# A change to a kernel

A Trainium2 kernel in raw Bass. Each change is traced through the code before it is run; then its result is given, and at the end why.

## The inputs

The reference program's inputs, by name, type and shape:

~~~text
x: float32 [2, 192, 64, 64]
L0_conv_w_qkv: float32 [576, 192]
L0_conv_b_qkv: float32 [576]
L0_conv_w_dw: float32 [576, 1, 3, 3]
L0_conv_b_dw: float32 [576]
L0_conv_w_proj: float32 [192, 192]
L0_conv_b_proj: float32 [192]
L0_conv_temperature: float32 [4, 1, 1]
L1_conv_ln_w: float32 [192]
L1_conv_ln_b: float32 [192]
L1_conv_Wq: float32 [192, 192]
L1_conv_Wk: float32 [192, 192]
L1_conv_Wv: float32 [192, 192]
L1_conv_w1: float32 [1]
L1_conv_w2: float32 [1]
~~~

## The kernel

This version passes the check below. Parts that the changes do not touch are left out, as marked.

~~~python
from contextlib import ExitStack
import concourse.bass as bass
from concourse import mybir
F32 = mybir.dt.float32
F16 = mybir.dt.float16
F32R = mybir.dt.float32r
ALU = mybir.AluOpType
ACT = mybir.ActivationFunctionType
AX_X = mybir.AxisListType.X
B, C, HH, WW = 2, 192, 64, 64
N = HH * WW
HEADS, HD = 4, 48
CT, CP = 2, 96
P = 128
HALF = 64
KR = HALF + HD
CH = 512
NCH = N // CH
KT = N // P
NB = 1024
NBL = N // NB
ROWS = CH // WW
TAPS = 9
# ... lines 24 to 31 left out
PR = 4
PAIRS = B * HEADS // 2
CONV_OPS = 2 * TAPS
SUM_M = 32
USE_FIRST = 8 + 2 + 8 + 8
USE_EVEN = 8 + 2
USE_ODD = 8 + 2 + 8 + 8
USE_PAIR = USE_EVEN + USE_ODD
GAIN = 64.0
FARTHEST = 14.0
SPAN = 8192.0
REACH = 8
class Uses:
    def __init__(self, base):
        self.base, self.n = base, 0
# ... lines 47 to 53 stand in the diff
        def psum(name, shape):
# ... lines 55 to 60 stand in the diff
        vec = sb("vec", [P, TILES_PAIR, TAPS + 2])
# ... lines 62 to 69 left out
        mhalf = sb("mhalf", [P, 2, KT])
# ... lines 71 to 80 left out
        prob = sb("prob", [P, PR, NB])
        vt = sb("vt", [P, 2, KT, HALF])
        group = sb("gn_group", [CP, CP])
        stats = sb("gn_stats", [CP, CT, NCH, 6])
        mv = sb("gn_mv", [CP, CT, 2])
        mean = sb("gn_mean", [CP, CT])
# ... lines 87 to 105 left out
        ident = sb("ident", [P, P])
# ... lines 107 to 114 left out
        ps_s = psum("ps_s", [P, 2, NB])
        ps_a = psum("ps_a", [P, 2, CH])
        ps_h = psum("ps_h", [P, 2, CH])
        z_in = [sem(f"z_in{i}") for i in range(ZS)]
        w_in = [sem(f"w_in{i}") for i in range(TILES_PAIR)]
        const_in = sem("const_in")
        help_full = sem("help_full")
        help_free = sem("help_free")
        conv_op = sem("conv_op")
# ... lines 124 to 127 left out
        powed = sem("powed")
        norm_op = sem("norm_op")
# ... lines 130 to 132 left out
        lo_done = sem("lo_done")
        split_in = [sem(f"split_in{i}") for i in range(2)]
        cur_set = sem("cur_set")
        scores = sem("scores")
        exped = sem("exped")
        pv_done = sem("pv_done")
# ... lines 139 to 165 left out
        diag_set = sem("diag_set")
# ... lines 167 to 172 stand in the diff
        with nc.Block() as block:
            @block.sync
            def _(sp):
# ... lines 176 to 280 left out
                for c in range(4):
                    cols = slice(c * NB, (c + 1) * NB)
                    half = slice(c * CH, (c + 1) * CH)
                    sp.wait_ge(unit_op, 2 * c + 2)
                    for r in range(2, 4):
                        sp.dma_start(k_b[r * REST:r * REST + TAIL, 0, cols], hi[HALF + REST:KR, c % 2, :]).then_inc(split_in[c % 2], 16)
                    sp.wait_ge(lo_done, c + 1)
                    for dst, src in ((k_a[HD:2 * HD], lo[HALF:KR]), (q_a[2 * HD:P], lo[0:REST])):
                        sp.dma_start(dst[:, 0, cols], src[:, c % 2, :]).then_inc(split_in[c % 2], 16)
                    for r in range(4):
                        sp.dma_start(q_b[r * REST:r * REST + TAIL, 0, half], lo[REST:HD, c % 2, (r % 2) * CH:(r % 2 + 1) * CH]
# ... lines 292 to 297 stand in the diff
                        sp.wait_ge(conv_op, CONV_OPS * (3 * i + 2))
# ... lines 299 to 310 left out
                    split_out(1, g + 1, 2 * STEPS * g + 1)
                    denominators(g, 2)
                    store_block(g, 2)
# ... lines 314 to 319 stand in the diff
                        load_z(range(4, 8), 3 * i + 3, nxt, base + 1)
# ... lines 321 to 340 left out
            def _(pool):
# ... lines 342 to 367 left out
                pool.tensor_tensor(root[:, :], root[:, :], half_t[:, :], ALU.pow).then_inc(rooted, 1)
                def pair(i, last):
                    prepare(2 * i + 1, 3 * i + 3)
                    if not last:
                        prepare(2 * i + 2, 3 * i + 4)
# ... lines 373 to 388 stand in the diff
                    act.wait_ge(help_full, n + 1)
                    if conv_needed:
                        act.wait_ge(conv_op, conv_needed)
                    rows = slice(1 + c * ROWS, 1 + (c + 1) * ROWS)
                    act.activation(pad[:, rows, 1:WW + 1], ps_h[0:KR, n % 2, :].rearrange("p (r c) -> p r c", c=WW),
                                   ACT.Identity, bias=vec[0:KR, slot, 0:1]).then_inc(help_free, 1)
# ... lines 395 to 487 left out
                head(0, 0)
# ... lines 489 to 495 stand in the diff
                    n, bank = use
# ... lines 497 to 503 left out
                def project(slot, tile, c, use):
                    n, bank = use
                    helper_free(n)
                    pe.wait_ge(z_in[c % ZS], 16 * (2 * (tile - 2) + c // ZS + 1))
                    for t in range(CT):
                        ins = pe.matmul(ps_h[0:KR, bank, :], w[:, slot, t, 0:KR], z[:, c % ZS, t, :],
                                        start=(t == 0), stop=(t == CT - 1))
                    ins.then_inc(help_full, 1)
# ... lines 512 to 582 left out
                def head(slot, g, base, prep, pairs_moved=None, last=False):
                    uses = Uses(base)
                    def weigh(a):
                        j, m = a // KT, a % KT
                        pe.wait_ge(exped, STEPS * g + a + 3)
                        if m == 0:
                            pe.wait_ge(acc_free, NBL * g + j + 1)
                        for h in range(2):
                            ins = pe.matmul(ps_a[h * HALF:(h + 1) * HALF, j % 2, :], vt[:, slot, m, :],
                                            prob[:, a % PR, h * CH:(h + 1) * CH], start=(m == 0), stop=(m == KT - 1))
                        ins.then_inc(pv_done, 1)
                    for a in range(0, STEPS, 2):
                        if a + 2 < STEPS:
                            score(slot, g, a + 2)
                        elif not last:
                            score(1 - slot, g + 1, 0)
                        if a == 0:
                            pe.wait_ge(help_free, base)
                            if pairs_moved is not None:
                                pe.wait_ge(vt_moved, pairs_moved)
                        weigh(a)
                        weigh(a + 1)
                        for n in (a, a + 1):
                            j, m = n // KT, n % KT
                            prep(j, m, uses)
                def even(i):
                    def prep(j, m, uses):
                        if j == 0 and m in range(3, 19, 2):
                            if m == 3:
                                pe.wait_ge(w_in[2], 48 * (i + 1))
                            project(2, 3 * i + 2, (m - 3) // 2, uses.next())
# ... lines 614 to 621 stand in the diff
                            if m == 3:
                                pe.wait_ge(w_in[0], 48 * (i + 2))
                            project(0, 3 * i + 3, (m - 3) // 2, uses.next())
# ... lines 625 to 635 left out
                pe.wait_ge(help_free, USE_FIRST)
                score(0, 0, 0)
                with pe.Fori(0, PAIRS - 1) as i:
                    even(i)
# ... lines 640 to 645 stand in the diff
                    dve.wait_ge(help_full, n + 1)
# ... lines 647 to 652 left out
                def conv(slot, dst, tiles, n_free, first=0, end=CONV_OPS):
                    dve.wait_ge(help_free, n_free)
                    for op in range(first, end):
# ... lines 656 to 658 left out
                        src = pad[:, r0 + dy:r0 + dy + HH // 2, dx:dx + WW]
# ... lines 660 to 835 left out
                def even(i):
# ... lines 837 to 854 left out
                    dve.wait_ge(pv_done, STEPS * g + 1)
                    dve.wait_ge(help_free, uses.base)
# ... lines 857 to 862 stand in the diff
                    if not last:
# ... lines 864 to 870 left out
                    if not last:
# ... lines 872 to 878 left out
                        v_uses = uses.base + uses.n
# ... lines 880 to 885 stand in the diff
                        conv(1, vv, 3 * i + 4, v_uses, 4, 7)
# ... lines 887 to 890 left out
                        split(g + 1, (3,))
# ... lines 892 to 910 stand in the diff
        def psum(name, shape):
            return ctx.enter_context(nc.psum_tensor(name, shape, F32))
        def sem(name):
            return ctx.enter_context(nc.semaphore(name))
        QB = 1024
        NQ = N // QB
# ... lines 917 to 920 left out
        USE = PRO + RB * NQ
        MX, CO = NQ + 3, 4
        KC = KT // NQ
# ... lines 924 to 929 stand in the diff
        vb = sb("vb", [P, N])
# ... lines 931 to 952 stand in the diff
        o_vb = vb[0:CP, :].rearrange("p (s t n) -> p s t n", s=NQ, t=CT)
        o_neg = neg[0:CP, :, :].rearrange("p s (t n) -> p s t n", t=CT)
        nbias = sb("nbias", [P, 2, NQ])
        nbmin = sb("nbmin", [P, 2])
        sums = sb("sums", [P, 2, NQ])
        fac = sb("fac", [P, 2, NQ])
        part = sb("part", [P, NQ])
        total = sb("total", [P, 1])
        coef = sb("coef", [P, 2, NQ])
# ... lines 962 to 999 stand in the diff
        s_free = sem("s_free")
# ... lines 1001 to 1007 stand in the diff
# ... lines 1008 to 1021 left out
# ... lines 1022 to 1029 stand in the diff
        relued = [sem(f"relued1_{i}") for i in range(NQ)]
        exped = [sem(f"exped1_{i}") for i in range(NQ)]
        squared = [sem(f"squared1_{i}") for i in range(NQ)]
        c_op = sem("c_op")
        p_made = [sem(f"p_made1_{i}") for i in range(NQ)]
        t_full = sem("t_full")
# ... lines 1036 to 1067 stand in the diff
                        sp.dma_start(res_dram[b, :, cols].rearrange("(t p) n -> p t n", p=CP), xg[:, :, cols]).then_inc(res_out, 16)
# ... lines 1069 to 1140 left out
                for b in range(B):
# ... lines 1142 to 1155 stand in the diff
                        pool.tensor_tensor(xs[:, c % 2, 1, :, :], g[:, :, c * CH:(c + 1) * CH],
                                           xs[:, c % 2, 0, :, :], ALU.subtract).then_inc(xl_made, 1)
# ... lines 1158 to 1178 left out
                    for t in range(RB + 1):
# ... lines 1180 to 1187 stand in the diff
                        if c >= 2:
                            act.wait_ge(var_full, NCH * b + c - 1)
                        act.activation(sq_buf[:, c % 2, :, :], g[:, :, c * CH:(c + 1) * CH], ACT.Square).then_inc(sq_made, 1)
# ... lines 1191 to 1338 left out
                    slot(RB - 1, 1, b + 1 < B)
# ... lines 1340 to 1383 stand in the diff
                    def mean_of(c):
# ... lines 1385 to 1399 left out
                    def q_and_v(c):
# ... lines 1401 to 1412 left out
                        ins.then_inc(s_full, 1)
                    mean_of(0)
                    for i in range(NCH + 1):
                        if i < NCH:
# ... lines 1417 to 1424 stand in the diff
                        c, h = u // 2, u % 2
# ... lines 1426 to 1481 left out
                    more = b + 1 < B
                    slot(RB - 1, 1, 0, False, ahead={6: (0,)} if more else {})
                    slot(RB, 0, 0, False, ahead={0: (1, 2, 3), 4: (4, 5), 6: (6, 7)} if more else {})
# ... lines 1485 to 1563 stand in the diff
                                                       op0=ALU.add, op1=ALU.add)
                    ins.then_inc(s_free, 1)
                    dve.wait_ge(s_free, b * PRO + 2 + c + 1)
                    for t in range(CT):
                        ins = dve.bn_stats(stats[:, t, c, :], xg[:, t, cols])
                    ins.then_inc(stat, 1)
                    dve.wait_ge(stat, (STAT + NCH) * b + c + 1)
                for b in range(B):
                    n = [NCH]
                    st = [(STAT + NCH) * b + NCH]
                    def full():
                        n[0] += 1
                        dve.wait_ge(s_full, b * USE + n[0])
                        return (n[0] - 1) % 2
                    def stat_step(ins):
# ... lines 1579 to 1602 stand in the diff
                    dve.scalar_tensor_tensor(out=gst[:, 3, :], in0=gst[:, 4, :], scalar=1.5, in1=gst[:, 3, :],
                                             op0=ALU.add, op1=ALU.mult).then_inc(g_ready, 1)
# ... lines 1605 to 1748 left out
def build(nc, a, out):
    consts = {k: a[k] for k in ("group", "mean", "ident", "ones_blk")}
    z_dram = nc.dram_tensor("z_scratch", [B, C, N], F32, kind="Internal").ap()
    ss_dram = nc.dram_tensor("ss_scratch", [2, N], F32, kind="Internal").ap()
# ... lines 1753 to 1766 stand in the diff
    import concourse.bacc as bacc
# ... lines 1768 to 1778 left out
    w_qkv = by_tile(L0_conv_w_qkv).reshape(12, 2, HD, CT, CP).transpose(0, 4, 3, 1, 2)
    vecs = np.concatenate([by_tile(L0_conv_b_qkv), by_tile(L0_conv_w_dw), by_tile(L0_conv_b_dw)], axis=3)
    temperature = np.asarray(L0_conv_temperature).reshape(1, HEADS)
# ... lines 1782 to 1811 left out
~~~

## The check

Each version is built for the chip and then run in the instruction-level simulator with its race detector on. The run must end, and the outputs must be finite and agree with the reference within bounds. A version can fail by a data race, a semaphore race, a deadlock, NaN or inf, wrong values, a read of memory that it has not written, or a refusal by the build. The simulator fills memory that was never written with NaN and refuses most reads of bytes that still belong to an earlier tile.

## Change 1, to the kernel above

~~~diff
--- before.py
+++ after.py
@@ -47,7 +47,18 @@
     def next(self):
         self.n += 1
         return self.base + self.n - 1, (self.n - 1) % 2
-def layer0(nc, x, z_dram, w_qkv, vecs, temperature, consts, ss_dram, rn_dram, den_dram, o_dram):
+def ahead_buffers(make):
+    return {
+        "wp": make("wp", [CP, CT, C]), "wq": make("wq", [CP, CT, C]), "wk": make("wk", [CP, CT, C]),
+        "wv": make("wv", [CP, CT, C]), "wqk": make("wqk", [CP, CT, C]), "pvec": make("pvec", [CP, CT, 3]),
+        "mixw": make("mixw", [P, 2]), "mix": make("mix", [P, 8]), "mtmp": make("mtmp", [P, 2]),
+        "group": make("group1", [CP, CP]), "meanm": make("meanm", [CP, CP]), "ident": make("ident1", [P, P]),
+        "stats": make("stats", [CP, CT, NCH, 6]), "half": make("mhalf1", [P, KT]),
+        "reach": make("reach", [CP, CT, 4]), "scale_v": make("scale_v", [CP, C]), "unscale": make("unscale", [CP, CT]),
+        "lift": make("lift", [CP, CT, 2]), "spread": make("spread", [CP, P]), "rrow": make("rrow", [P, C]),
+        "krow": make("krow", [P, C]), "top": make("top", [P, 4]),
+    }
+def layer0(nc, x, z_dram, w_qkv, vecs, temperature, consts, ss_dram, rn_dram, den_dram, o_dram, o_by_image, weights):
     with ExitStack() as ctx:
         def sb(name, shape, dt=F32, scope=None):
             return (scope or ctx).enter_context(nc.sbuf_tensor(name, shape, dt))
@@ -55,6 +66,12 @@
             return ctx.enter_context(nc.psum_tensor(name, shape, F32))
         def sem(name):
             return ctx.enter_context(nc.semaphore(name))
+        with ExitStack() as ahead:
+            a_xg = sb("a_xg", [CP, CT, N], F32, ahead)
+            a_o = sb("a_o", [CP, NCH, CT, CH], F32, ahead)
+            a_rest = sb("a_rest", [P, 7 * CH], F32, ahead)
+            a = ahead_buffers(lambda name, shape: sb("a_" + name, shape, F32, ahead))
+        a_g = a_rest[0:CP, 0:CT * 480].rearrange("p (t n) -> p t n", t=CT)
         ZS = 4
         z = sb("z", [CP, ZS, CT, CH])
         w = sb("w", [CP, TILES_PAIR, CT, P])
@@ -167,6 +184,15 @@
         vt_moved = sem("vt_moved")
         far_full = sem("far_full")
         far_out = sem("far_out")
+        a_in = sem("a_in")
+        a_loaded = sem("a_loaded")
+        a_exp = sem("a_exp")
+        a_set = sem("a_set")
+        a_mix = sem("a_mix")
+        a_pow_asked = sem("a_pow_asked")
+        a_reach = sem("a_reach")
+        a_product = sem("a_product")
+        a_sum = sem("a_sum")
         STEPS = NBL * KT
         FAR = 5
         NCONST = 3
@@ -292,6 +318,21 @@
                                      ).then_inc(split_in[c % 2], 16)
                 load_z(range(4), 2, 0, None)
                 sp.wait_ge(far_out, 8 - FAR)
+                def load_ahead():
+                    heads = B * HEADS
+                    sp.wait_ge(help_free, USE_FIRST + (PAIRS - 1) * USE_PAIR + USE_EVEN)
+                    sp.wait_ge(conv_op, CONV_OPS * (3 * PAIRS))
+                    sp.wait_ge(norm_op, 5 * heads)
+                    sp.wait_ge(lo_done, 4 * heads)
+                    for name in ("wq", "wk", "wv", "wp", "pvec"):
+                        sp.dma_start(a[name][:, :, :], weights[name]).then_inc(a_in, 16)
+                    sp.dma_start(a["mixw"][:, :], weights["mix"].partition_broadcast(P)).then_inc(a_in, 16)
+                    for name, src in (("group", "group"), ("meanm", "mean"), ("ident", "ident")):
+                        sp.dma_start(a[name][:, :], consts[src]).then_inc(a_in, 16)
+                    for c in range(NCH):
+                        cols = slice(c * CH, (c + 1) * CH)
+                        for to, src in ((a_o[:, c, :, :], o_by_image[0]), (a_xg[:, :, cols], x[0])):
+                            sp.dma_start(to, src[:, cols].rearrange("(t p) n -> p t n", p=CP)).then_inc(a_loaded, 16)
                 def pair(i, last):
                     base, g = USE_FIRST + i * USE_PAIR, 2 * i
                     if not last:
@@ -314,6 +355,8 @@
                     denominators(g, 3)
                     store_block(g, 3)
                     base, g = base + USE_EVEN, g + 1
+                    if last:
+                        load_ahead()
                     if not last:
                         sp.wait_ge(conv_op, CONV_OPS * (3 * i + 3))
                         load_w(2, 3 * i + 5)
@@ -373,16 +416,25 @@
                 with pool.Fori(0, PAIRS - 1) as i:
                     pair(i, False)
                 pair(PAIRS - 1, True)
+                pool.wait_ge(a_in, 16 * 9)
+                pool.memset(a["spread"][:, :], 1.0).then_inc(a_set, 1)
+                pool.memset(a["half"][:, :], -0.5).then_inc(a_set, 1)
+                pool.wait_ge(a_set, 2)
+                pool.wait_ge(a_pow_asked, 1)
+                pool.tensor_tensor(a["mix"][:, 6:7], a["mix"][:, 5:6], a["half"][:, 0:1], ALU.pow).then_inc(a_set, 1)
             @block.scalar
             def _(act):
-                def head(slot, g):
+                def head(slot, g, last=False):
                     act.wait_ge(cur_set, g + 1)
-                    for a in range(STEPS):
-                        act.wait_ge(scores, 2 * (STEPS * g + a) + 2)
-                        if a >= PR or not isinstance(g, int) or g > 0:
-                            act.wait_ge(pv_done, STEPS * g + a - PR + 1)
-                        act.activation(prob[:, a % PR, :], ps_s[:, a % 2, :], ACT.Exp,
+                    for n in range(STEPS):
+                        act.wait_ge(scores, 2 * (STEPS * g + n) + 2)
+                        if n >= PR or not isinstance(g, int) or g > 0:
+                            act.wait_ge(pv_done, STEPS * g + n - PR + 1)
+                        act.activation(prob[:, n % PR, :], ps_s[:, n % 2, :], ACT.Exp,
                                        bias=cur[:, slot:slot + 1], scale=1.0 / SPLIT).then_inc(exped, 1)
+                        if last and n == KT:
+                            act.wait_ge(a_in, 16 * 9)
+                            act.activation(a["mix"][:, 0:2], a["mixw"][:, :], ACT.Exp).then_inc(a_exp, 1)
                 def evac_project(slot, c, conv_needed):
                     n = 0 if slot == 0 else 9 if c < 5 else 10
                     n += c
@@ -489,7 +541,7 @@
                 with act.Fori(0, PAIRS - 1) as i:
                     head(1, 2 * i + 1)
                     head(0, 2 * i + 2)
-                head(1, 2 * PAIRS - 1)
+                head(1, 2 * PAIRS - 1, True)
             @block.tensor
             def _(pe):
                 def project_first(slot, c, use):
@@ -614,8 +666,45 @@
                         if j == 1 and m in (18, 22):
                             sums((m - 18) // 4, 2 * i + 1, uses.next())
                     head(0, 2 * i, USE_FIRST + i * USE_PAIR, prep)
+                def fuse_weights():
+                    pe.wait_ge(a_in, 16 * 9)
+                    for o in range(CT):
+                        for t in range(CT):
+                            ins = pe.matmul(ps_h[0:CP, 0, o * C:(o + 1) * C], a["wq"][:, t, o * CP:(o + 1) * CP], a["wk"][:, t, :],
+                                            start=(t == 0), stop=(t == CT - 1))
+                    ins.then_inc(a_product, 1)
+                def reach_weights():
+                    pe.wait_ge(a_reach, REACH)
+                    pe.wait_ge(a_set, 2)
+                    for t in range(CT):
+                        pe.matmul(ps_h[0:CP, 0, 0:C], a["meanm"][:, :], a_g[:, t, 0:C], start=(t == 0), stop=(t == CT - 1))
+                    for o in range(CT):
+                        for t in range(CT):
+                            pe.matmul(ps_h[0:CP, 1, o * 8:o * 8 + 2], a_g[:, t, o * CP:(o + 1) * CP], a["meanm"][:, 0:2],
+                                      start=(t == 0), stop=(t == CT - 1))
+                    for t in range(CT):
+                        pe.matmul(ps_h[:, 0, C:2 * C], a["spread"][:, :], a_g[:, t, C:2 * C], start=(t == 0), stop=(t == CT - 1))
+                    for t in range(CT):
+                        ins = pe.matmul(ps_h[:, 1, HALF + t * CP:HALF + (t + 1) * CP], a["spread"][:, :], a_g[:, t, 2 * C:2 * C + CP],
+                                        start=True, stop=True)
+                    ins.then_inc(a_product, 1)
+                def project_ahead(c):
+                    pe.wait_ge(a_loaded, 32 * NCH)
+                    if c < 2:
+                        pe.wait_ge(exped, STEPS * B * HEADS + 2)
+                    else:
+                        pe.wait_ge(a_sum, 2 * (c - 2) + 1)
+                    for o in range(CT):
+                        for t in range(CT):
+                            ins = pe.matmul(ps_s[0:CP, c % 2, o * CH:(o + 1) * CH], a["wp"][:, t, o * CP:(o + 1) * CP],
+                                            a_o[:, c, t, :], start=(t == 0), stop=(t == CT - 1))
+                    ins.then_inc(a_product, 1)
                 def odd(i, last):
                     def prep(j, m, uses):
+                        if last and j == 1 and m == 8:
+                            fuse_weights()
+                        if last and j == 2 and m == 0:
+                            reach_weights()
                         if last:
                             return
                         if j == 0 and m in range(3, 19, 2):
@@ -640,6 +729,8 @@
                     odd(i, False)
                 even(PAIRS - 1)
                 odd(PAIRS - 1, True)
+                for c in range(NCH):
+                    project_ahead(c)
             @block.vector
             def _(dve):
                 def full(n):
@@ -857,6 +948,82 @@
                     dve.tensor_copy(vt[:, 1, :, 0:HD], later[:, :, :]).then_inc(vt_moved, 1)
                     copy_acc(g, 3)
                     finish(g, 3)
+                m = [0]
+                def mix_step(ins):
+                    m[0] += 1
+                    ins.then_inc(a_mix, 1)
+                    dve.wait_ge(a_mix, m[0])
+                k = [0]
+                def reach_step(ins):
+                    k[0] += 1
+                    ins.then_inc(a_reach, 1)
+                    dve.wait_ge(a_reach, k[0])
+                def prepare_weights():
+                    dve.wait_ge(a_exp, 1)
+                    mix_step(dve.tensor_tensor(a["mix"][:, 2:3], a["mix"][:, 0:1], a["mix"][:, 1:2], ALU.add))
+                    mix_step(dve.reciprocal(a["mix"][:, 3:4], a["mix"][:, 2:3]))
+                    mix_step(dve.tensor_scalar(a["mix"][:, 4:6], a["mix"][:, 0:2], a["mix"][:, 3:4], None, ALU.mult))
+                    dve.tensor_scalar(a["mix"][:, 5:6], a["mix"][:, 5:6], 1e-30, None, ALU.max).then_inc(a_pow_asked, 1)
+                    dve.wait_ge(a_pow_asked, 1)
+                    dve.wait_ge(a_set, 3)
+                    mix_step(dve.scalar_tensor_tensor(out=a["mtmp"][:, 0:1], in0=a["mix"][:, 5:6], scalar=-0.5, in1=a["mix"][:, 6:7], op0=ALU.mult, op1=ALU.mult))
+                    mix_step(dve.tensor_tensor(a["mtmp"][:, 1:2], a["mtmp"][:, 0:1], a["mix"][:, 6:7], ALU.mult))
+                    mix_step(dve.scalar_tensor_tensor(out=a["mix"][:, 6:7], in0=a["mtmp"][:, 1:2], scalar=1.5, in1=a["mix"][:, 6:7], op0=ALU.add, op1=ALU.mult))
+                    mix_step(dve.tensor_tensor(a["mix"][:, 7:8], a["mix"][:, 5:6], a["mix"][:, 6:7], ALU.mult))
+                    dve.wait_ge(a_product, 1)
+                    dve.tensor_scalar(a["wqk"][:, :, :], ps_h[0:CP, 0, 0:CT * C].rearrange("p (t c) -> p t c", t=CT), a["mix"][0:CP, 7:8], None,
+                                      ALU.mult).then_inc(a_mix, 1)
+                    dve.wait_ge(a_mix, m[0] + 1)
+                    reach_step(dve.scalar_tensor_tensor(out=a["reach"][:, :, 0:2], in0=a["pvec"][:, :, 1:3], scalar=-1.0, in1=a["pvec"][:, :, 1:3],
+                                                        op0=ALU.mult, op1=ALU.max))
+                    reach_step(dve.scalar_tensor_tensor(out=a["reach"][:, :, 2:3], in0=a["reach"][:, :, 0:1], scalar=FARTHEST,
+                                                        in1=a["reach"][:, :, 1:2], op0=ALU.mult, op1=ALU.add))
+                    for i, matrix in enumerate((a["wv"], a["wqk"])):
+                        reach_step(dve.scalar_tensor_tensor(out=a_g[:, :, i * C:(i + 1) * C], in0=matrix[:, :, :], scalar=-1.0,
+                                                            in1=matrix[:, :, :], op0=ALU.mult, op1=ALU.max))
+                    for t in range(CT):
+                        reach_step(dve.tensor_scalar(a_g[:, t, 0:2 * C], a_g[:, t, 0:2 * C], a["reach"][:, t, 2:3], None, ALU.mult))
+                        reach_step(dve.tensor_scalar(a_g[:, t, 2 * C:2 * C + CP], a["ident"][0:CP, 0:CP], a["reach"][:, t, 2:3], None, ALU.mult))
+                def fit_weights():
+                    dve.wait_ge(a_product, 2)
+                    dve.tensor_scalar(a["lift"][:, :, 0:1], a["reach"][:, :, 2:3], 1e-30, 1.0 / SPAN, ALU.max, ALU.mult)
+                    dve.tensor_copy(a["rrow"][:, :], ps_h[:, 1, HALF:HALF + C])
+                    reach_step(dve.tensor_scalar(a["scale_v"][:, :], ps_h[0:CP, 0, 0:C], 1e-30, C / SPAN, ALU.max, ALU.mult))
+                    dve.reciprocal(a["lift"][:, :, 1:2], a["lift"][:, :, 0:1])
+                    dve.reciprocal(a["scale_v"][:, :], a["scale_v"][:, :])
+                    reach_step(dve.tensor_tensor(a["krow"][:, :], a["rrow"][:, :], ps_h[:, 0, C:2 * C], ALU.mult))
+                    reach_step(dve.tensor_reduce(a["top"][:, 0:1], a["krow"][:, :], AX_X, ALU.max))
+                    reach_step(dve.tensor_scalar(a["top"][:, 1:2], a["top"][:, 0:1], 1e-30, 1.0 / SPAN, ALU.max, ALU.mult))
+                    dve.reciprocal(a["top"][:, 2:3], a["top"][:, 1:2])
+                    reach_step(dve.tensor_scalar(a["mtmp"][:, 0:1], a["mix"][:, 7:8], -GAIN, None, ALU.mult))
+                    reach_step(dve.reciprocal(a["top"][:, 3:4], a["mtmp"][:, 0:1]))
+                    dve.scalar_tensor_tensor(out=a["mix"][:, 6:7], in0=a["mix"][:, 6:7], scalar=-1.0 / SPAN, in1=a["top"][:, 1:2],
+                                             op0=ALU.mult, op1=ALU.mult)
+                    for t in range(CT):
+                        dve.tensor_scalar(a["pvec"][:, t, 1:3], a["pvec"][:, t, 1:3], a["lift"][:, t, 1:2], None, ALU.mult)
+                    reach_step(dve.tensor_scalar(a["rrow"][:, :], a["rrow"][:, :], a["top"][:, 2:3], None, ALU.mult))
+                    dve.tensor_scalar(a["pvec"][:, :, 1:2], a["pvec"][:, :, 1:2], -(2.0 ** 0.5), None, ALU.mult)
+                    for t in range(CT):
+                        dve.scalar_tensor_tensor(out=a["wqk"][:, t, :], in0=a["wqk"][:, t, :], scalar=a["lift"][:, t, 0:1], in1=a["rrow"][0:CP, :],
+                                                 op0=ALU.mult, op1=ALU.mult)
+                        dve.scalar_tensor_tensor(out=a["wv"][:, t, :], in0=a["wv"][:, t, :], scalar=a["lift"][:, t, 0:1], in1=a["scale_v"][:, :],
+                                                 op0=ALU.mult, op1=ALU.mult)
+                        ins = dve.tensor_scalar(a["unscale"][:, t:t + 1], ps_h[0:CP, 1, t * 8:t * 8 + 1], 1e-30, C / SPAN,
+                                                ALU.max, ALU.mult)
+                    reach_step(ins)
+                def residual_ahead(c):
+                    cols = slice(c * CH, (c + 1) * CH)
+                    dve.wait_ge(a_product, 2 + c + 1)
+                    dve.wait_ge(a_loaded, 32 * NCH)
+                    for t in range(CT):
+                        ins = dve.scalar_tensor_tensor(out=a_xg[:, t, cols], in0=ps_s[0:CP, c % 2, t * CH:(t + 1) * CH],
+                                                       scalar=a["pvec"][:, t, 0:1], in1=a_xg[:, t, cols],
+                                                       op0=ALU.add, op1=ALU.add)
+                    ins.then_inc(a_sum, 1)
+                    dve.wait_ge(a_sum, 2 * c + 1)
+                    for t in range(CT):
+                        ins = dve.bn_stats(a["stats"][:, t, c, :], a_xg[:, t, cols])
+                    ins.then_inc(a_sum, 1)
                 def odd(i, last):
                     uses = Uses(USE_FIRST + i * USE_PAIR + USE_EVEN)
                     g = 2 * i + 1
@@ -880,6 +1047,8 @@
                         norms(g + 1)
                     copy_acc(g, 1)
                     finish(g, 1)
+                    if last:
+                        prepare_weights()
                     if not last:
                         conv(1, vv, 3 * i + 4, v_uses, 0, 4)
                         split(g + 1, (0,))
@@ -892,19 +1061,29 @@
                         conv(1, vv, 3 * i + 4, v_uses, 13, CONV_OPS)
                     copy_acc(g, 2)
                     finish(g, 2)
+                    if last:
+                        fit_weights()
                     if not last:
                         dve.wait_ge(pv_done, STEPS * g + 1)
                         dve.wait_ge(vt_moved, i + 1)
                         for q in range(8):
                             evac_vt(q, uses.next())
                     copy_acc(g, 3)
+                    if last:
+                        residual_ahead(0)
+                        residual_ahead(1)
                     finish(g, 3)
+                    if last:
+                        for c in range(2, NCH):
+                            residual_ahead(c)
+                        dve.wait_ge(a_sum, 2 * NCH)
                 with dve.Fori(0, PAIRS - 1) as i:
                     even(i)
                     odd(i, False)
                 even(PAIRS - 1)
                 odd(PAIRS - 1, True)
-def layer1(nc, x, o_dram, weights, consts, m_dram, r_dram, res_dram, q_dram, out):
+        return {**a, "xg": a_xg}
+def layer1(nc, x, o_dram, res_dram, q_dram, out, a):
     with ExitStack() as ctx:
         def sb(name, shape, dt=F32, scope=None):
             return (scope or ctx).enter_context(nc.sbuf_tensor(name, shape, dt))
@@ -924,6 +1103,25 @@
         RT = 2 * C // P
         QT = 4
         MORE = C - P
+        with ExitStack() as first:
+            sb("below_sq", [CP, 2, CT, N], F32, first)
+            sq_buf = sb("sq_buf", [CP, 2, CT, CH], F32, first)
+        kst = sb("kst", [P, RT, N], F16)
+        with ExitStack() as second:
+            below_xs = sb("below_xs", [CP, CT, 2 * CH], F32, second)
+            xs = sb("xs", [CP, 2, 2, CT, CH], F16, second)
+            qst = sb("qst", [CP, 2, 2, CT, CH], F16, second)
+        at_hi = sb("at_hi", [P, 2, KT, P], F16)
+        at_lo = sb("at_lo", [P, 2, KT, P], F16)
+        p_hi = sb("p_hi", [P, N], F16)
+        p_lo = sb("p_lo", [P, N], F16)
+        qs = sb("qs", [P, 2, QT, P], F16)
+        res = sb("res", [CP, 2, CT, P])
+        ot = sb("ot", [CP, 2, CT, P])
+        ahead_buffers(lambda name, shape: sb("kept_" + name, shape))
+        xg, wqk, wv, wp, pvec, mix = a["xg"], a["wqk"], a["wv"], a["wp"], a["pvec"], a["mix"]
+        group, meanm, ident, stats, mhalf = a["group"], a["meanm"], a["ident"], a["stats"], a["half"]
+        unscale, top = a["unscale"], a["top"]
         gp = sb("gp", [P, CT, N])
         g = gp[0:CP, :, :]
         prob = [gp[:, s, :] for s in range(2)]
@@ -931,22 +1129,8 @@
         rn = sb("rn", [P, N])
         sqr = [vb, rn]
         v_hl = sb("v_hl", [P, KT, 2 * C], F16)
-        wq = sb("wq", [CP, CT, C])
-        wk = sb("wk", [CP, CT, C])
-        wqk = sb("wqk", [CP, CT, C])
-        wv = sb("wv", [CP, CT, C])
-        wp = sb("wp", [CP, CT, C])
-        pvec = sb("pvec", [CP, CT, 3])
-        mixw = sb("mixw", [P, 2])
-        mix = sb("mix", [P, 8])
-        mtmp = sb("mtmp", [P, 2])
-        group = sb("group1", [CP, CP])
-        meanm = sb("meanm", [CP, CP])
-        ident = sb("ident1", [P, P])
-        stats = sb("stats", [CP, CT, NCH, 6])
         mv = sb("mv", [CP, CT, 2])
         gst = sb("gst", [CP, 5, CT])
-        mhalf = sb("mhalf1", [P, KT])
         eps2 = sb("eps2", [CP, 1])
         warm = sb("warm", [CP, 1])
         neg = sb("neg", [P, NQ, QB])
@@ -962,38 +1146,13 @@
         m1 = sb("m1", [P, 2])
         inv = sb("inv", [P, 2])
         back = sb("back", [P, 2])
-        reach = sb("reach", [CP, CT, 4])
-        scale_v = sb("scale_v", [CP, C])
-        unscale = sb("unscale", [CP, CT])
-        lift = sb("lift", [CP, CT, 2])
-        spread = sb("spread", [CP, P])
-        rrow = sb("rrow", [P, C])
-        krow = sb("krow", [P, C])
-        top = sb("top", [P, 4])
         ob = sb("ob", [P, C])
         ob_lo = sb("ob_lo", [P, C])
-        with ExitStack() as first:
-            xg = sb("xg", [CP, CT, N], F32, first)
-            o_all = sb("o_all", [CP, NCH, CT, CH], F32, first)
-            sq_buf = sb("sq_buf", [CP, 2, CT, CH], F32, first)
         def o_at(b, c):
-            return o_all[:, c, :, :] if b == 0 else o_vb[:, c, :, :] if c < NQ else o_neg[:, c - NQ, :, :]
-        kst = sb("kst", [P, RT, N], F16)
-        with ExitStack() as second:
-            below_xs = sb("below_xs", [CP, CT, 2 * CH], F32, second)
-            xs = sb("xs", [CP, 2, 2, CT, CH], F16, second)
-            qst = sb("qst", [CP, 2, 2, CT, CH], F16, second)
-        at_hi = sb("at_hi", [P, 2, KT, P], F16)
-        at_lo = sb("at_lo", [P, 2, KT, P], F16)
-        p_hi = sb("p_hi", [P, N], F16)
-        p_lo = sb("p_lo", [P, N], F16)
-        qs = sb("qs", [P, 2, QT, P], F16)
-        res = sb("res", [CP, 2, CT, P])
-        ot = sb("ot", [CP, 2, CT, P])
+            return o_vb[:, c, :, :] if c < NQ else o_neg[:, c - NQ, :, :]
         ps_s = psum("ps_s1", [P, 2, QB])
         ps_t = psum("ps_t1", [P, 2, CH])
         ps_o = psum("ps_o1", [P, 2 * CH])
-        const_in = sem("const_in1")
         chunk_in = [sem(f"chunk_in{i}") for i in range(NCH)]
         lin_made = sem("lin_made")
         s_full = sem("s_full")
@@ -1001,7 +1160,6 @@
         s_taken = sem("s_taken")
         stat = sem("stat")
         f_full = sem("f_full")
-        wqk_set = sem("wqk_set")
         pow_asked = sem("pow_asked1")
         powed = sem("powed1")
         g_ready = sem("g_ready")
@@ -1022,8 +1180,7 @@
         ph_made = sem("ph_made")
         ql_made = sem("ql_made")
         q_out = [sem(f"q_out{i}") for i in range(2)]
-        mix_op = sem("mix_op")
-        mix_exp = sem("mix_exp")
+        eps_set = sem("eps_set")
         qs_in = [sem(f"qs_in{i}") for i in range(2)]
         mx_op = sem("mx_op")
         fac_made = sem("fac_made")
@@ -1036,32 +1193,18 @@
         hi_made = [sem(f"hi_made{i}") for i in range(NQ)]
         lo_made = [sem(f"lo_made1_{i}") for i in range(NQ)]
         turned = [sem(f"turned{i}") for i in range(NQ)]
-        reach_op = sem("reach_op")
-        reach_full = sem("reach_full")
         w_done = sem("w_done")
         ob_lo_made = sem("ob_lo_made")
         ob_made = sem("ob_made")
         res_in = [sem(f"res_in{i}") for i in range(2)]
         ot_made = sem("ot_made")
         ot_out = [sem(f"ot_out{i}") for i in range(2)]
-        NCONST = 9
         STAT = 8
         FUSE = 2
         with nc.Block() as block:
             @block.sync
             def _(sp):
-                for dst, src in ((wp, weights["wp"]), (wq, weights["wq"]), (wk, weights["wk"]), (wv, weights["wv"])):
-                    sp.dma_start(dst[:, :, :], src).then_inc(const_in, 16)
-                sp.dma_start(pvec[:, :, :], weights["pvec"]).then_inc(const_in, 16)
-                sp.dma_start(mixw[:, :], weights["mix"].partition_broadcast(P)).then_inc(const_in, 16)
-                sp.dma_start(group[:, :], consts["group"]).then_inc(const_in, 16)
-                sp.dma_start(meanm[:, :], consts["mean"]).then_inc(const_in, 16)
-                sp.dma_start(ident[:, :], consts["ident"]).then_inc(const_in, 16)
                 def image(b):
-                    for c in range(NCH if b == 0 else 0):
-                        cols = slice(c * CH, (c + 1) * CH)
-                        for to, src in ((o_at(b, c), o_dram[b]), (xg[:, :, cols], x[b])):
-                            sp.dma_start(to, src[:, cols].rearrange("(t p) n -> p t n", p=CP)).then_inc(chunk_in[c], 16)
                     for h in range(2):
                         sp.wait_ge(xg_made, 2 * CT * b + CT * (h + 1))
                         cols = slice(h * N // 2, (h + 1) * N // 2)
@@ -1142,14 +1285,9 @@
                     image(b)
             @block.gpsimd
             def _(pool):
-                pool.memset(spread[:, :], 1.0)
-                pool.memset(eps2[:, :], 2e-5)
-                pool.memset(mhalf[:, :], -0.5).then_inc(powed, 1)
-                pool.wait_ge(powed, 1)
-                pool.wait_ge(pow_asked, 1)
-                pool.tensor_tensor(mix[:, 6:7], mix[:, 5:6], mhalf[:, 0:1], ALU.pow).then_inc(powed, 1)
+                pool.memset(eps2[:, :], 2e-5).then_inc(eps_set, 1)
                 for b in range(B):
-                    pool.wait_ge(pow_asked, b + 2)
+                    pool.wait_ge(pow_asked, b + 1)
                     pool.tensor_tensor(gst[:, 3, :], gst[:, 2, :], mhalf[0:CP, 0:CT], ALU.pow).then_inc(powed, 1)
                     for c in range(NCH):
                         pool.wait_ge(xh_made, NCH * b + c + 1)
@@ -1180,8 +1318,7 @@
                         slot(t, t % 2)
             @block.scalar
             def _(act):
-                act.wait_ge(const_in, 16 * NCONST)
-                act.activation(mix[:, 0:2], mixw[:, :], ACT.Exp).then_inc(mix_exp, 1)
+                act.wait_ge(eps_set, 1)
                 for b in range(B):
                     def square_dev(c):
                         act.wait_ge(dev_made, NCH * b + c + 1)
@@ -1340,44 +1477,22 @@
                     slot(RB, 0)
             @block.tensor
             def _(pe):
-                pe.wait_ge(const_in, 16 * NCONST)
-                for o in range(CT):
-                    for t in range(CT):
-                        ins = pe.matmul(ps_o[0:CP, o * C:(o + 1) * C], wq[:, t, o * CP:(o + 1) * CP], wk[:, t, :],
-                                        start=(t == 0), stop=(t == CT - 1))
-                ins.then_inc(f_full, 1)
+                pe.sem_inc(s_full, NCH)
                 def project(b, c):
                     o_c = o_at(b, c)
-                    pe.wait_ge(chunk_in[c], 32 * (b + 1))
+                    pe.wait_ge(chunk_in[c], 32 * b)
                     pe.wait_ge(s_free, b * PRO + c + 1)
                     for o in range(CT):
                         for t in range(CT):
                             ins = pe.matmul(ps_s[0:CP, c % 2, o * CH:(o + 1) * CH], wp[:, t, o * CP:(o + 1) * CP],
                                             o_c[:, t, :], start=(t == 0), stop=(t == CT - 1))
                     ins.then_inc(s_full, 1)
-                    if not b and c == 2:
-                        pe.wait_ge(reach_op, REACH)
-                        for t in range(CT):
-                            pe.matmul(ps_t[0:CP, 0, 0:C], meanm[:, :], g[:, t, 0:C], start=(t == 0), stop=(t == CT - 1))
-                        for o in range(CT):
-                            for t in range(CT):
-                                ins = pe.matmul(ps_t[0:CP, 1, o * 8:o * 8 + 2], g[:, t, o * CP:(o + 1) * CP], meanm[:, 0:2],
-                                                start=(t == 0), stop=(t == CT - 1))
-                        for t in range(CT):
-                            pe.matmul(ps_t[:, 0, C:2 * C], spread[:, :], g[:, t, C:2 * C], start=(t == 0), stop=(t == CT - 1))
-                        for t in range(CT):
-                            ins = pe.matmul(ps_t[:, 1, HALF + t * CP:HALF + (t + 1) * CP], spread[:, :], g[:, t, 2 * C:2 * C + CP],
-                                            start=True, stop=True)
-                        ins.then_inc(reach_full, 1)
                 for b in range(B):
                     n = [NCH]
                     def pair_free():
                         n[0] += 1
                         pe.wait_ge(s_free, b * PRO + n[0])
                         return (n[0] - 1) % 2
-                    if not b:
-                        for c in range(NCH):
-                            project(b, c)
                     for j, src in enumerate((0, 2)):
                         pe.wait_ge(stat, (STAT + NCH) * b + NCH + (2 if j == 0 else 6))
                         pe.matmul(ps_o[0:CP, j * 8:j * 8 + CT], group[:, :], gst[:, src, :], start=True, stop=True).then_inc(f_full, 1)
@@ -1417,8 +1532,6 @@
                             variance_of(i)
                         if i + 1 < NCH:
                             mean_of(i + 1)
-                        if i == 1:
-                            pe.wait_ge(wqk_set, 1)
                         if i >= 1:
                             q_and_v(i - 1)
                     def score_half(row, s, j, u, first=False):
@@ -1485,79 +1598,12 @@
                     turn_output(RB - 1, 1)
             @block.vector
             def _(dve):
-                dve.sem_inc(s_free, 2)
-                dve.wait_ge(const_in, 16 * NCONST)
-                m = [0]
-                def mix_step(ins):
-                    m[0] += 1
-                    ins.then_inc(mix_op, 1)
-                    dve.wait_ge(mix_op, m[0])
-                dve.wait_ge(mix_exp, 1)
-                mix_step(dve.tensor_tensor(mix[:, 2:3], mix[:, 0:1], mix[:, 1:2], ALU.add))
-                mix_step(dve.reciprocal(mix[:, 3:4], mix[:, 2:3]))
-                mix_step(dve.tensor_scalar(mix[:, 4:6], mix[:, 0:2], mix[:, 3:4], None, ALU.mult))
-                dve.tensor_scalar(mix[:, 5:6], mix[:, 5:6], 1e-30, None, ALU.max).then_inc(pow_asked, 1)
-                dve.wait_ge(pow_asked, 1)
-                dve.wait_ge(powed, 2)
-                mix_step(dve.scalar_tensor_tensor(out=mtmp[:, 0:1], in0=mix[:, 5:6], scalar=-0.5, in1=mix[:, 6:7], op0=ALU.mult, op1=ALU.mult))
-                mix_step(dve.tensor_tensor(mtmp[:, 1:2], mtmp[:, 0:1], mix[:, 6:7], ALU.mult))
-                mix_step(dve.scalar_tensor_tensor(out=mix[:, 6:7], in0=mtmp[:, 1:2], scalar=1.5, in1=mix[:, 6:7], op0=ALU.add, op1=ALU.mult))
-                mix_step(dve.tensor_tensor(mix[:, 7:8], mix[:, 5:6], mix[:, 6:7], ALU.mult))
-                dve.wait_ge(f_full, 1)
-                dve.tensor_scalar(wqk[:, :, :], ps_o[0:CP, 0:CT * C].rearrange("p (t c) -> p t c", t=CT), mix[0:CP, 7:8], None,
-                                  ALU.mult).then_inc(mix_op, 1)
-                dve.wait_ge(mix_op, m[0] + 1)
-                k = [0]
-                def reach_step(ins):
-                    k[0] += 1
-                    ins.then_inc(reach_op, 1)
-                    dve.wait_ge(reach_op, k[0])
-                reach_step(dve.scalar_tensor_tensor(out=reach[:, :, 0:2], in0=pvec[:, :, 1:3], scalar=-1.0, in1=pvec[:, :, 1:3],
-                                                    op0=ALU.mult, op1=ALU.max))
-                reach_step(dve.scalar_tensor_tensor(out=reach[:, :, 2:3], in0=reach[:, :, 0:1], scalar=FARTHEST,
-                                                    in1=reach[:, :, 1:2], op0=ALU.mult, op1=ALU.add))
-                for i, matrix in enumerate((wv, wqk)):
-                    reach_step(dve.scalar_tensor_tensor(out=g[:, :, i * C:(i + 1) * C], in0=matrix[:, :, :], scalar=-1.0,
-                                                        in1=matrix[:, :, :], op0=ALU.mult, op1=ALU.max))
-                for t in range(CT):
-                    reach_step(dve.tensor_scalar(g[:, t, 0:2 * C], g[:, t, 0:2 * C], reach[:, t, 2:3], None, ALU.mult))
-                    reach_step(dve.tensor_scalar(g[:, t, 2 * C:2 * C + CP], ident[0:CP, 0:CP], reach[:, t, 2:3], None, ALU.mult))
-                def fit_weights(step):
-                    if step == 0:
-                        dve.wait_ge(reach_full, 1)
-                        dve.tensor_scalar(lift[:, :, 0:1], reach[:, :, 2:3], 1e-30, 1.0 / SPAN, ALU.max, ALU.mult)
-                        dve.tensor_copy(rrow[:, :], ps_t[:, 1, HALF:HALF + C])
-                        reach_step(dve.tensor_scalar(scale_v[:, :], ps_t[0:CP, 0, 0:C], 1e-30, C / SPAN, ALU.max, ALU.mult))
-                        dve.reciprocal(lift[:, :, 1:2], lift[:, :, 0:1])
-                        dve.reciprocal(scale_v[:, :], scale_v[:, :])
-                    if step == 1:
-                        reach_step(dve.tensor_tensor(krow[:, :], rrow[:, :], ps_t[:, 0, C:2 * C], ALU.mult))
-                        reach_step(dve.tensor_reduce(top[:, 0:1], krow[:, :], AX_X, ALU.max))
-                        reach_step(dve.tensor_scalar(top[:, 1:2], top[:, 0:1], 1e-30, 1.0 / SPAN, ALU.max, ALU.mult))
-                        dve.reciprocal(top[:, 2:3], top[:, 1:2])
-                    if step == 2:
-                        reach_step(dve.tensor_scalar(mtmp[:, 0:1], mix[:, 7:8], -GAIN, None, ALU.mult))
-                        reach_step(dve.reciprocal(top[:, 3:4], mtmp[:, 0:1]))
-                        dve.scalar_tensor_tensor(out=mix[:, 6:7], in0=mix[:, 6:7], scalar=-1.0 / SPAN, in1=top[:, 1:2],
-                                                 op0=ALU.mult, op1=ALU.mult)
-                        for t in range(CT):
-                            dve.tensor_scalar(pvec[:, t, 1:3], pvec[:, t, 1:3], lift[:, t, 1:2], None, ALU.mult)
-                        reach_step(dve.tensor_scalar(rrow[:, :], rrow[:, :], top[:, 2:3], None, ALU.mult))
-                    if step == 3:
-                        dve.tensor_scalar(pvec[:, :, 1:2], pvec[:, :, 1:2], -(2.0 ** 0.5), None, ALU.mult)
-                        for t in range(CT):
-                            dve.scalar_tensor_tensor(out=wqk[:, t, :], in0=wqk[:, t, :], scalar=lift[:, t, 0:1], in1=rrow[0:CP, :],
-                                                     op0=ALU.mult, op1=ALU.mult)
-                            dve.scalar_tensor_tensor(out=wv[:, t, :], in0=wv[:, t, :], scalar=lift[:, t, 0:1], in1=scale_v[:, :],
-                                                     op0=ALU.mult, op1=ALU.mult)
-                            ins = dve.tensor_scalar(unscale[:, t:t + 1], ps_t[0:CP, 1, t * 8:t * 8 + 1], 1e-30, C / SPAN,
-                                                    ALU.max, ALU.mult)
-                        ins.then_inc(wqk_set, 1)
-                        dve.wait_ge(wqk_set, 1)
+                dve.sem_inc(s_free, 2 + NCH)
+                dve.sem_inc(stat, NCH)
                 def residual(b, c):
                     cols = slice(c * CH, (c + 1) * CH)
                     dve.wait_ge(s_full, b * USE + c + 1)
-                    dve.wait_ge(chunk_in[c], 32 * (b + 1))
+                    dve.wait_ge(chunk_in[c], 32 * b)
                     for t in range(CT):
                         ins = dve.scalar_tensor_tensor(out=xg[:, t, cols], in0=ps_s[0:CP, c % 2, t * CH:(t + 1) * CH],
                                                        scalar=pvec[:, t, 0:1], in1=xg[:, t, cols],
@@ -1579,24 +1625,19 @@
                         st[0] += 1
                         ins.then_inc(stat, 1)
                         dve.wait_ge(stat, st[0])
-                    if not b:
-                        for c in range(NCH):
-                            residual(b, c)
-                            if 3 <= c < 7:
-                                fit_weights(c - 3)
                     for t in range(CT):
                         ins = dve.bn_aggr(mv[:, t, :], stats[:, t, :, :].rearrange("p c s -> p (c s)"))
                     stat_step(ins)
                     stat_step(dve.tensor_copy(gst[:, 0, :], mv[:, :, 0]))
-                    dve.wait_ge(f_full, 1 + FUSE * b + 1)
+                    dve.wait_ge(f_full, FUSE * b + 1)
                     stat_step(dve.tensor_tensor(gst[:, 1, :], gst[:, 0, :], ps_o[0:CP, 0:CT], ALU.subtract))
                     stat_step(dve.tensor_copy(gst[:, 0, :], ps_o[0:CP, 0:CT]))
                     stat_step(dve.tensor_tensor(gst[:, 1, :], gst[:, 1, :], gst[:, 1, :], ALU.mult))
                     stat_step(dve.tensor_tensor(gst[:, 2, :], gst[:, 1, :], mv[:, :, 1], ALU.add))
-                    dve.wait_ge(f_full, 1 + FUSE * b + 2)
+                    dve.wait_ge(f_full, FUSE * b + 2)
                     dve.tensor_scalar(gst[:, 2, :], ps_o[0:CP, 8:8 + CT], 1e-5, None, ALU.add).then_inc(pow_asked, 1)
-                    dve.wait_ge(pow_asked, b + 2)
-                    dve.wait_ge(powed, b + 3)
+                    dve.wait_ge(pow_asked, b + 1)
+                    dve.wait_ge(powed, b + 1)
                     stat_step(dve.scalar_tensor_tensor(out=gst[:, 4, :], in0=gst[:, 2, :], scalar=-0.5, in1=gst[:, 3, :],
                                                        op0=ALU.mult, op1=ALU.mult))
                     stat_step(dve.tensor_tensor(gst[:, 4, :], gst[:, 4, :], gst[:, 3, :], ALU.mult))
@@ -1753,14 +1794,13 @@
     rn_dram = nc.dram_tensor("rn_scratch", [2, N], F32, kind="Internal").ap()
     den_dram = nc.dram_tensor("den_scratch", [B * HEADS, N], F32, kind="Internal").ap()
     o_dram = nc.dram_tensor("o_scratch", [B * HEADS, HD, N], F32, kind="Internal").ap()
-    m_dram = nc.dram_tensor("m_scratch", [1, N], F32, kind="Internal").ap()
-    r_dram = nc.dram_tensor("r_scratch", [1, N], F32, kind="Internal").ap()
     res_dram = nc.dram_tensor("res_scratch", [B, C, N], F32, kind="Internal").ap()
     q_dram = nc.dram_tensor("q_scratch", [4 * P, N], F16, kind="Internal").ap()
-    layer0(nc, a["x"], z_dram, a["w_qkv"], a["vecs"], a["temperature"], consts, ss_dram, rn_dram, den_dram, o_dram)
     o_by_image = o_dram.rearrange("(b h) d n -> b (h d) n", b=B)
-    layer1(nc, a["x"], o_by_image, {k: a[k] for k in ("wp", "wq", "wk", "wv", "pvec", "mix")}, consts, m_dram, r_dram,
-           res_dram, q_dram, out)
+    weights = {k: a[k] for k in ("wp", "wq", "wk", "wv", "pvec", "mix")}
+    ahead = layer0(nc, a["x"], z_dram, a["w_qkv"], a["vecs"], a["temperature"], consts, ss_dram, rn_dram, den_dram, o_dram,
+                   o_by_image, weights)
+    layer1(nc, a["x"], o_by_image, res_dram, q_dram, out, ahead)
 def kernel(x, L0_conv_w_qkv, L0_conv_b_qkv, L0_conv_w_dw, L0_conv_b_dw, L0_conv_w_proj, L0_conv_b_proj,
            L0_conv_temperature, L1_conv_ln_w, L1_conv_ln_b, L1_conv_Wq, L1_conv_Wk, L1_conv_Wv, L1_conv_w1, L1_conv_w2):
     import numpy as np
~~~

### Trace

1. Hunks in order.
- `ahead_buffers`, and a scope `ahead` in layer0 holding `a_xg`, `a_o`, `a_rest` and 22 small tensors. It is closed before `z`, `w` and the rest are allocated. `a_g` is a view of `a_rest`.
- Nine semaphores, `a_in` to `a_sum`.
- SP: `load_ahead` (9 DMAs on `a_in`, 16 on `a_loaded`), called between the two heads of the last pair.
- Pool: two memsets and a pow, counted on `a_set`.
- ACT: one Exp at `n == KT` of the last head, on `a_exp`.
- PE: `fuse_weights` and `reach_weights` into `ps_h`, `project_ahead` into `ps_s`, on `a_product`.
- DVE: `prepare_weights`, `fit_weights`, `residual_ahead`. The tensors are returned.
- layer1: allocation reordered with `below_sq` and `kept_` placeholders. The prologue is removed. Counts change on `s_full`, `s_free`, `stat`, `f_full`, `pow_asked`, `powed`, `chunk_in`, and `eps_set` is new.
- build: two DRAM scratches dropped.

2. Addresses, bytes per partition, taking allocation as a stack from the same base in both layers.
- layer0: `a_xg` 0–32768, `a_o` 32768–65536, `a_rest` 7·512·4 = 14336 to 79872, then the small tensors.
- layer1: `kst` 3·4096·2 = 24576. `second` 8192+8192+8192 reaches 49152. With `QT = 4` inferred shapes, `at_hi` and `at_lo` are 2·32·128·2 = 16384 each and reach 81920 if placed after `second`.
- That does not match 79872, so the sum is redone: `second` is closed before `at_hi`, which therefore starts at 24576. `at_hi`, `at_lo` reach 57344; `p_hi`, `p_lo` 8192 each reach 73728; `qs` 2048, `res` 2048, `ot` 2048 reach 79872.
- The `kept_` tensors thus start at 79872, on the `a_` small tensors, in the same order and shapes. `below_sq` is 65536, so `sq_buf` sits at 65536, as far above the start of its scope as it did after `xg` and `o_all`. `xg` stays at 0–32768. The layer1 layout is the old one reordered.

3. Aliasing inside layer0. `z`, `w`, `vec` and later tensors take the same bytes as the `a_` tensors, up to about 79872 + 3840·2 + small, near 92 KiB. Is any tensor there still live in the last head? `load_ahead` waits for `help_free` at 26 + 3·36 + 10 = 144, the base of the last odd head; `conv_op` 18·12 = 216, all 12 tiles; `norm_op` 40; `lo_done` 32. These retire projections, convolutions, norms and splits. The tensors allocated between `vec` and `prob` are left out, so which of them lie below 92 KiB cannot be formed. `hi` and `lo` are read by the split DMAs, whose completion is on `split_in`, not among the four waits. The steady-state `split_out` lines are left out. The Trainium skill (DMA: Bandwidth & Descriptors) states that DMAs on one queue are not ordered, so if `hi` or `lo` lies on those bytes, this rests on an earlier SP wait that is not printed.

4. Compute writes into aliased bytes. Pool's memsets follow `pool.wait_ge(a_in, 16 * 9)`, the full 144, so they inherit the four waits. ACT's Exp has the same wait. DVE's first write follows `a_exp`. The `a_g` writes follow in DVE order. All sit behind `load_ahead`.

5. Deadlock around `a_in`. ACT stalls at step 32 of head 7 until `load_ahead` lands. SP reaches it after `store_block(6, 3)`, which needs DVE's `finish(6, 3)`, needing `pv_done` of head 6 and at most step 1 of head 7. That is before step 32, so ACT is released. PE at `j=2, m=0` (a = 64) waits `a_reach` 8. DVE runs `prepare_weights` after `copy_acc(g, 1)`, needing `pv_done` through a = 63, already issued, and `a_product` 1 from a = 40. Count of `reach_step`: 2 + 2 + 2·2 = 8 = `REACH`. `fit_weights` then needs `a_product` 2, issued at a = 64. No cycle forms.

6. `ps_h`. `fuse_weights` writes bank 0, columns 0–384. PE waited `help_free >= base` at a = 0 and the last head takes no uses. The two groups run one after the other; the Trainium skill (PSUM — Partial Sum Buffer) says a start clears bits and leaves data, so group 0's result survives. `reach_weights` overwrites bank 0 after `a_reach` 8, and DVE waited `a_mix` m+1 for the `wqk` read before any reach step. `a_set` 2 covers `spread`. DVE reads `ps_h` only after `a_product` 2, and PE writes it no more. `evac_vt` is skipped when last. All DVE instructions have one PSUM input.

7. `ps_s` in `project_ahead`. For c < 2 the wait is `exped >= STEPS*8 + 2` = 1026, while the printed increments give 128·8 = 1024. `weigh` waits `STEPS * g + a + 3`, which for g = 7, a = 127 is 1026 too, so the passing code carries an offset of 2 and 1026 is the last exp. For c = 2 the wait is `a_sum` 1, the add of chunk 0; c = 7 waits 11, the add of chunk 5 (2·5+1). DVE waits `a_product` c+3: 3 for c = 0, 10 for c = 7, total 2 + 8 = 10. `a_loaded` is waited at the full 256.

8. Semaphore ordering on `a_sum`. The adds and `bn_stats` all come from DVE in queue order, one at a time, so a value names one instruction. `bn_stats` of chunk c follows `wait_ge(a_sum, 2c+1)`. The closing wait is 16. `a_set` increments come from Pool alone, waited at 2 before the third.

9. Same-engine hazards. `tensor_scalar` on `pvec[:, :, 1:2]` follows the `rrow` reach step. `residual_ahead` reads `pvec[:, t, 0:1]` after the final `reach_step(ins)`. Inside `fit_weights` the unfenced writes of `lift`, `rrow`, `scale_v` and `top[:, 2:3]` are each followed by a fenced step before their reader, and the DVE queue is in order.

10. layer1 counts. `s_free` 2 + 8 = 10 and `stat` 8, `s_full` 8 replace eight residuals and projections. PE's first wait is `stat` 10, reached after `bn_aggr` and the copy. `f_full` loses its 1. `pow_asked` is b+1, `powed` b+1 with both earlier increments removed. `chunk_in` for b = 1 is 32, two DMAs. ACT reads `eps2` after `eps_set`. Removed waits on `const_in` and `wqk_set` are replaced by the block boundary, since DVE ends layer0 after all of them. `g` is no longer used as scratch. All read names (`xg`, `stats`, `half`, `unscale`, `top` among them) are written in layer0 under the returned handles; the `kept_` handles are never accessed.

11. Weighing. The counts, banks and addresses agree on every printed line. Open points are the liveness of unprinted layer0 tensors under the `a_` range and the use of handles after their scope closed, neither shown to fail. The riskiest new access is the DMA into `a_xg` and `a_o` over `z`, `w` and the conv buffers, closed by the four waits opening `load_ahead`. The forecast is a pass, with a race on aliased bytes the next most likely.

Verdict before the run: it passes the check (chance of passing: 66 in 100).

### Result

The version passed the check. It also gave the right result on a Trainium2 chip.

## Why change 1 passed

A near version read memory that it had not written, or went out of bounds:

~~~text
RuntimeError: Attempt to read data for sbuf tensor stats (id: 110) accessed memory that's potentially conflicting with
  - a_stats (line 64, 
~~~

From that version to this one (the hunks that bear on the fault; 9 others are left out):

~~~diff
--- before.py
+++ after.py
@@ -1088,5 +1083,6 @@
                 even(PAIRS - 1)
                 odd(PAIRS - 1, True)
-def layer1(nc, x, o_dram, res_dram, q_dram, out):
+        return {**a, "xg": a_xg}
+def layer1(nc, x, o_dram, res_dram, q_dram, out, a):
     with ExitStack() as ctx:
         def sb(name, shape, dt=F32, scope=None):
@@ -1109,6 +1105,5 @@
         MORE = C - P
         with ExitStack() as first:
-            xg = sb("xg", [CP, CT, N], F32, first)
-            o_all = sb("o_all", [CP, NCH, CT, CH], F32, first)
+            sb("below_sq", [CP, 2, CT, N], F32, first)
             sq_buf = sb("sq_buf", [CP, 2, CT, CH], F32, first)
         kst = sb("kst", [P, RT, N], F16)
@@ -1124,6 +1119,6 @@
         res = sb("res", [CP, 2, CT, P])
         ot = sb("ot", [CP, 2, CT, P])
-        a = ahead_buffers(lambda name, shape: sb(name, shape))
-        wqk, wv, wp, pvec, mix = a["wqk"], a["wv"], a["wp"], a["pvec"], a["mix"]
+        ahead_buffers(lambda name, shape: sb("kept_" + name, shape))
+        xg, wqk, wv, wp, pvec, mix = a["xg"], a["wqk"], a["wv"], a["wp"], a["pvec"], a["mix"]
         group, meanm, ident, stats, mhalf = a["group"], a["meanm"], a["ident"], a["stats"], a["half"]
         unscale, top = a["unscale"], a["top"]
@@ -1804,7 +1799,7 @@
     o_by_image = o_dram.rearrange("(b h) d n -> b (h d) n", b=B)
     weights = {k: a[k] for k in ("wp", "wq", "wk", "wv", "pvec", "mix")}
-    layer0(nc, a["x"], z_dram, a["w_qkv"], a["vecs"], a["temperature"], consts, ss_dram, rn_dram, den_dram, o_dram,
-           o_by_image, weights)
-    layer1(nc, a["x"], o_by_image, res_dram, q_dram, out)
+    ahead = layer0(nc, a["x"], z_dram, a["w_qkv"], a["vecs"], a["temperature"], consts, ss_dram, rn_dram, den_dram, o_dram,
+                   o_by_image, weights)
+    layer1(nc, a["x"], o_by_image, res_dram, q_dram, out, ahead)
 def kernel(x, L0_conv_w_qkv, L0_conv_b_qkv, L0_conv_w_dw, L0_conv_b_dw, L0_conv_w_proj, L0_conv_b_proj,
            L0_conv_temperature, L1_conv_ln_w, L1_conv_ln_b, L1_conv_Wq, L1_conv_Wk, L1_conv_Wv, L1_conv_w1, L1_conv_w2):
~~~

The most fragile place is the hand-over between layers. Layer0 writes `a["stats"]` with `bn_stats`, and layer1 reads it at once in `dve.bn_aggr(mv[:, t, :], stats[:, t, :, :]...)`.

The rule comes from the check and the message: most reads, this one among them, are refused while the bytes belong to another tensor, even when the address agrees. The near version allocated fresh tensors in layer1 with `a = ahead_buffers(lambda name, shape: sb(name, shape))`. For image 0, nothing had written the new `stats` before that read. The message names the pair: `stats` conflicting with `a_stats`.

The passing version returns `{**a, "xg": a_xg}` and reads through those handles, as in `xg, wqk, wv, wp, pvec, mix = a["xg"], ...`. The line `ahead_buffers(lambda name, shape: sb("kept_" + name, shape))` only reserves space, so `gp` and later tensors do not land on the 22 small prepared tensors.

With allocation as a stack, both layers reach the same offset: 32768 + 32768 + 14336 = 79872 in layer0, and 24576 + 2·16384 + 2·8192 + 3·2048 = 79872 in layer1. `below_sq` takes 65536 bytes, what `xg` and `o_all` took together.

With equal addresses the near version would likely have read the right bytes on a chip (not run). The passing version's chip result comes from its own run.

The trace in hindsight. Step 10 decided it: the names are written "under the returned handles; the `kept_` handles are never accessed", backed by the 79872 sum of step 2. Two slips do not touch the verdict. Step 3 puts the end of the `a_` range near 92 KiB, but the printed shapes add up to 79872 + 7680 + 4752 = 92304 bytes, about 90 KiB before any padding. Step 6 says DVE reads `ps_h` only after `a_product` 2, which holds for `fit_weights` alone; `prepare_weights` reads bank 0 after `a_product` 1.

Step 11 left the use of handles after their scope closed as a doubt; the near run shows that reading through new handles is what fails. The race-free run settles the liveness doubt of step 3.

Steps 3, 5 (`finish(6, 3)`), 7 (the offset of 2 on `exped`) and 10 (`chunk_in`, block boundary) rested on left-out lines or inference. No step checked the read of `o_by_image[0]` in `load_ahead` against the earlier stores; those waits are not printed.

To carry over. When work moves into an earlier block and its SBUF results are read in a later one, check that the reader uses the handle that wrote the bytes. Also add up both allocation orders to confirm that placeholders keep new tensors off those bytes.
